# A change to a kernel

A Trainium2 kernel in Tile. Each change is traced through the code before it is run; then its result is given, and at the end why.

## The inputs

The reference program's inputs, by name, type and shape:

~~~text
L0_attn_a_x: float32 [4, 2048, 256]
L0_attn_a_Wq: float32 [256, 256]
L0_attn_a_bq: float32 [256]
L0_attn_a_Wk: float32 [256, 256]
L0_attn_a_bk: float32 [256]
L0_attn_a_Wv: float32 [256, 256]
L0_attn_a_bv: float32 [256]
L0_attn_a_weights: float32 [16, 16, 16]
L0_attn_b_Wq_w: float32 [256, 256]
L0_attn_b_Wq_b: float32 [256]
L0_attn_b_Wk_w: float32 [256, 256]
L0_attn_b_Wk_b: float32 [256]
L0_attn_b_Wv_w: float32 [256, 256]
L0_attn_b_Wv_b: float32 [256]
L0_attn_b_Wo_w: float32 [256, 256]
L0_attn_b_Wo_b: float32 [256]
L0_attn_b_Ww_w: float32 [16, 256]
L0_attn_b_Ww_b: float32 [16]
L0_attn_b_Wr_w: float32 [16, 256]
L0_attn_b_Wr_b: float32 [16]
L0_ffn_w_gate: float32 [704, 256]
L0_ffn_w_up: float32 [704, 256]
L0_ffn_w_down: float32 [256, 704]
~~~

## The kernel

This version passes the check below.

~~~python
import math
from contextlib import ExitStack
import concourse.bass as bass
import concourse.tile as tile
from concourse import mybir
from concourse.masks import make_identity
from concourse._compat import with_exitstack
F32 = mybir.dt.float32
I32 = mybir.dt.int32
AF = mybir.ActivationFunctionType
ALU = mybir.AluOpType
AX = mybir.AxisListType
PSUM = bass.MemoryType.PSUM
P = 128
D = 256
NH = 16
HD = 16
BLK = 16
FF = 704
HF = FF // 2
HC = [(0, 128), (128, 128), (256, 96)]
HP = 384
LN_EPS = 1e-5
EXP_BITS = 0x7F800000
MAGIC = 1.5 * 2.0**22
BELOW = 1.0 - 2.0**-21
def blocks(ap, n=BLK):
    return ap.rearrange("p (g e) -> p g e", e=n)
def over_blocks(ap, n=BLK):
    return ap.unsqueeze(2).to_broadcast([ap.shape[0], ap.shape[1], n])
@with_exitstack
def kernel_body(
    ctx: ExitStack,
    tc: tile.TileContext,
    x: bass.AP,
    a_wqT: bass.AP,
    a_wkT: bass.AP,
    a_wvT: bass.AP,
    a_wq: bass.AP,
    a_wk: bass.AP,
    a_bq: bass.AP,
    a_bk: bass.AP,
    a_bv: bass.AP,
    a_mapT: bass.AP,
    b_wqT: bass.AP,
    b_wkT: bass.AP,
    b_wvT: bass.AP,
    b_wwT: bass.AP,
    b_wrT: bass.AP,
    b_woT: bass.AP,
    b_bq: bass.AP,
    b_bk: bass.AP,
    b_bv: bass.AP,
    b_bw: bass.AP,
    b_br: bass.AP,
    b_bo: bass.AP,
    w_gate: bass.AP,
    w_up: bass.AP,
    w_down: bass.AP,
    out: bass.AP,
):
    nc = tc.nc
    S, NB, _ = x.shape
    NJ = NB // P
    GT = S * P
    KC = D // P
    NV = D + 2 * NH
    wp = ctx.enter_context(tc.tile_pool(name="w", bufs=1))
    xp = ctx.enter_context(tc.tile_pool(name="x", bufs=8))
    small = ctx.enter_context(tc.tile_pool(name="small", bufs=4))
    fp = ctx.enter_context(tc.tile_pool(name="f", bufs=2))
    ps = ctx.enter_context(tc.tile_pool(name="ps", bufs=2, space=PSUM))
    def one(shape, name, pool=wp, dtype=F32):
        return pool.tile(shape, dtype, tag=name, name=name)
    def ps_mm(name):
        return ps.tile([P, 512], F32, tag="mm", name=name, bufs=4)
    def ps_tp(name):
        return ps.tile([P, 512], F32, tag="tp", name=name, bufs=2)
    def ps_side(name):
        return ps.tile([P, 512], F32, tag="side", name=name, bufs=2)
    def group_tile(name):
        return fp.tile([P, S, D], F32, tag="tok", name=name, bufs=4)
    def turned_tile(name):
        return fp.tile([P, KC, GT], F32, tag="turned", name=name, bufs=6)
    ident = one([P, P], "ident")
    make_identity(nc, ident)
    nhalf = one([P, S], "nhalf")
    nc.gpsimd.memset(nhalf, -0.5)
    xj = {}
    def load_x(j, name):
        xj[j] = xp.tile([P, S, D], F32, tag="x", name=f"{name}{j}")
        nc.sync.dma_start(
            xj[j], x[:, j * P : (j + 1) * P, :].rearrange("s p d -> p s d")
        )
    def load_wT(dst, src):
        nc.scalar.dma_start(dst, src.rearrange("(c p) n -> p c n", p=P))
    def load_row(dst, src):
        nc.scalar.dma_start(dst, src.unsqueeze(0).to_broadcast([P, src.shape[0]]))
    wgT = one([P, KC, FF], "wgT")
    wuT = one([P, KC, FF], "wuT")
    wdT = one([P, 6, D], "wdT")
    wvz = one([P, KC, 2 * D], "wvz")
    bvz = one([P, 2 * D], "bvz")
    wqkB = one([P, KC, 2 * D], "wqkB")
    wvgB = one([P, KC, NV], "wvgB")
    woB = one([P, KC, D], "woB")
    bqkB = one([P, 2 * D], "bqkB")
    bvgB = one([P, NV], "bvgB")
    boB = one([P, D], "boB")
    lb = one([P, 1], "lb")
    hqs = [one([P, 2, HP], f"hq{i}", fp) for i in range(3)]
    for hq in hqs:
        nc.gpsimd.memset(hq[:, :, HF:], 0.0)
    norms = {}
    def new_norm(key, pool=small, bufs=6):
        kw = dict(bufs=bufs) if pool is small else {}
        tag = "" if pool is small else f"{key[0]}{key[1]}"
        mv = pool.tile([P, S, 2], F32, tag="mv" + tag, name=f"mv_{key[0]}{key[1]}", **kw)
        rstd = pool.tile([P, S], F32, tag="rstd" + tag, name=f"rstd_{key[0]}{key[1]}", **kw)
        norms[key] = mv, rstd
    def take_stats(key, xs, s):
        bn = small.tile([P, 6], F32, tag="bn", name=f"bn_{key[0]}{key[1]}_{s}")
        nc.vector.bn_stats(bn, xs)
        nc.vector.bn_aggr(norms[key][0][:, s, :], bn)
    def take_rstd(key):
        mv, y = norms[key]
        v = small.tile([P, S], F32, tag="vare", name=f"vare_{key[0]}{key[1]}")
        t = small.tile([P, S], F32, tag="newt", name=f"newt_{key[0]}{key[1]}")
        nc.gpsimd.tensor_scalar(v, mv[:, :, 1], 1.0, LN_EPS, ALU.mult, ALU.add)
        nc.gpsimd.tensor_tensor(y, v, nhalf, ALU.pow)
        nc.gpsimd.tensor_mul(t, y, y)
        nc.gpsimd.tensor_mul(t, t, v)
        nc.gpsimd.tensor_scalar(t, t, -0.5, 1.5, ALU.mult, ALU.add)
        nc.gpsimd.tensor_mul(y, y, t)
    def normalize(dst, key, j):
        mv, rstd = norms[key]
        for s in range(S):
            nc.vector.tensor_scalar(
                dst[:, s, :],
                xj[j][:, s, :],
                mv[:, s, 0:1],
                rstd[:, s : s + 1],
                ALU.subtract,
                ALU.mult,
            )
    def transpose_group(dst, src, name):
        for c in range(KC):
            tp = ps_tp(f"{name}_{c}")
            for s in range(S):
                nc.tensor.transpose(
                    tp[:, s * P : (s + 1) * P], src[:, s, c * P : (c + 1) * P], ident
                )
            nc.scalar.copy(dst[:, c, :], tp)
    def quantize(pool, src, dst, p, n, name, wide=1024):
        g = n // BLK
        amax = pool.tile([P, wide // BLK], F32, tag="amax", name=f"amax_{name}")[:p, :g]
        sc = pool.tile([P, wide // BLK], F32, tag="sc", name=f"sc_{name}")[:p, :g]
        rs = pool.tile([P, wide // BLK], F32, tag="rs", name=f"rs_{name}")[:p, :g]
        a = pool.tile([P, wide], F32, tag="qa", name=f"qa_{name}")[:p, :n]
        m = pool.tile([P, wide], F32, tag="qm", name=f"qm_{name}")[:p, :n]
        nc.vector.tensor_reduce(
            amax, blocks(src), AX.X, ALU.max, apply_absolute_value=True
        )
        nc.vector.tensor_scalar(sc, amax, 1.0 / 6.0, 1e-12, ALU.mult, ALU.max)
        nc.vector.reciprocal(rs, sc)
        nc.vector.scalar_tensor_tensor(
            blocks(a), blocks(src), BELOW, over_blocks(rs), ALU.mult, ALU.mult
        )
        nc.vector.tensor_scalar(
            m.bitcast(I32), a.bitcast(I32), EXP_BITS, None, ALU.bitwise_and
        )
        nc.vector.tensor_scalar(m, m, 1.0, MAGIC, ALU.max, ALU.mult)
        nc.vector.tensor_add(a, a, m)
        nc.vector.tensor_sub(a, a, m)
        scb = over_blocks(sc)
        a = blocks(a)
        if len(dst.shape) == 4:
            a = a.rearrange("p (h g) e -> p h g e", h=dst.shape[1])
            scb = scb.rearrange("p (h g) e -> p h g e", h=dst.shape[1])
        nc.gpsimd.tensor_mul(dst, a, scb)
    def prepare_ffn(pool):
        R = FF // 8
        for w, wT, name in ((w_gate, wgT, "g"), (w_up, wuT, "u")):
            for i in range(4):
                raw = pool.tile([P, FF], F32, tag="wraw", name=f"w{name}{i}")[:R, : 2 * D]
                nc.gpsimd.dma_start(
                    raw.rearrange("p (t k) -> p t k", t=2),
                    w[2 * R * i : 2 * R * (i + 1), :].rearrange("(t p) k -> p t k", p=R),
                )
                wq = pool.tile([P, FF], F32, tag="wq", name=f"wq{name}{i}")[:R, : 2 * D]
                quantize(fp, raw, blocks(wq), R, 2 * D, f"w{name}{i}")
                tp = ps_tp(f"tpw{name}{i}")
                for c in range(KC):
                    for t in range(2):
                        nc.tensor.transpose(
                            tp[:, (2 * c + t) * R : (2 * c + t + 1) * R],
                            wq[:, t * D + c * P : t * D + (c + 1) * P],
                            ident[:R, :R],
                        )
                nc.scalar.copy(
                    wT[:, :, 2 * R * i : 2 * R * (i + 1)],
                    tp[:, : 4 * R].rearrange("p (c n) -> p c n", c=2),
                )
        for i in range(2):
            raw = pool.tile([P, FF], F32, tag="wraw", name=f"wd{i}")
            nc.gpsimd.dma_start(raw, w_down[i * P : (i + 1) * P, :])
            wq = pool.tile([P, FF], F32, tag="wq", name=f"wqd{i}")
            quantize(fp, raw, blocks(wq), P, FF, f"wd{i}")
            for h in range(2):
                tp = ps_tp(f"tpwd{i}{h}")
                for c, (at, n) in enumerate(HC):
                    nc.tensor.transpose(
                        tp[:n, c * P : (c + 1) * P],
                        wq[:, h * HF + at : h * HF + at + n],
                        ident,
                    )
                nc.scalar.copy(
                    wdT[:, 3 * h : 3 * h + 2, i * P : (i + 1) * P],
                    tp[:, : 2 * P].rearrange("p (c n) -> p c n", c=2),
                )
                n = HC[2][1]
                nc.scalar.copy(
                    wdT[:n, 3 * h + 2, i * P : (i + 1) * P], tp[:n, 2 * P : 3 * P]
                )
    def attention_a_sums():
        with tc.tile_pool(name="a1", bufs=1) as ap1:
            wqkA = one([P, KC, 2 * D], "wqkA", ap1)
            for j in range(NJ):
                load_x(j, "xa")
                if j == 0:
                    load_wT(wqkA[:, :, :D], a_wqT)
                    load_wT(wqkA[:, :, D:], a_wkT)
            bcol = one([P, 4], "bcol", ap1)
            nc.scalar.dma_start(bcol[:, 0:2], a_bq.rearrange("(c p) -> p c", p=P))
            nc.scalar.dma_start(bcol[:, 2:4], a_bk.rearrange("(c p) -> p c", p=P))
            wnat = one([P, 2, KC, D], "wnat", ap1)
            load_wT(wnat[:, 0], a_wq)
            load_wT(wnat[:, 1], a_wk)
            mapT = one([P, KC, P], "mapT", ap1)
            nc.gpsimd.memset(mapT, 0.0)
            for h in range(NH):
                o = (h % 8) * HD
                nc.gpsimd.dma_start(mapT[o : o + HD, h // 8, o : o + HD], a_mapT[h])
            load_wT(wvz[:, :, :D], a_wvT)
            load_row(bvz[:, :D], a_bv)
            load_wT(wqkB[:, :, :D], b_wqT)
            load_wT(wqkB[:, :, D:], b_wkT)
            load_wT(wvgB[:, :, :D], b_wvT)
            load_wT(wvgB[:, :, D : D + NH], b_wwT)
            load_wT(wvgB[:, :, D + NH :], b_wrT)
            load_wT(woB, b_woT)
            load_row(bqkB[:, :D], b_bq)
            load_row(bqkB[:, D:], b_bk)
            load_row(bvgB[:, :D], b_bv)
            load_row(bvgB[:, D : D + NH], b_bw)
            load_row(bvgB[:, D + NH :], b_br)
            load_row(boB, b_bo)
            ones = one([P, P], "ones", ap1)
            nc.gpsimd.memset(ones, 1.0)
            grow = one([P, 2 * D], "grow", ap1)
            load_row(grow[:, :D], a_bq)
            load_row(grow[:, D:], a_bk)
            xna = [one([P, S, D + 1], f"xna{i}", ap1) for i in range(2)]
            for t in xna:
                nc.gpsimd.memset(t[:, :, D:], 1.0)
            gram = [ps_side(f"gram{c}") for c in range(KC)]
            for j in range(NJ):
                new_norm(("a", j), wp)
                for s in range(S):
                    take_stats(("a", j), xj[j][:, s, :], s)
                take_rstd(("a", j))
                xn = xna[j % 2]
                normalize(xn[:, :, :D], ("a", j), j)
                for s in range(S):
                    edge = dict(start=(j + s == 0), stop=(j == NJ - 1 and s == S - 1))
                    for c in range(KC):
                        nc.tensor.matmul(
                            gram[c][:, : D + 1 - c * P],
                            xn[:, s, c * P : (c + 1) * P],
                            xn[:, s, c * P :],
                            **edge,
                        )
            prepare_ffn(ap1)
            g00 = one([P, P], "g00", ap1)
            nc.vector.tensor_copy(g00, gram[0][:, :P])
            g01 = one([P, P], "g01", ap1)
            nc.vector.tensor_scalar_mul(g01, gram[0][:, P:D], 2.0)
            g11 = one([P, P], "g11", ap1)
            nc.vector.tensor_copy(g11, gram[1][:, :P])
            sums = one([P, KC], "sums", ap1)
            nc.vector.tensor_scalar_mul(sums[:, 0:1], gram[0][:, D : D + 1], 2.0)
            nc.vector.tensor_scalar_mul(sums[:, 1:2], gram[1][:, P : P + 1], 2.0)
            prod = one([P, KC, 2 * D], "prod", ap1)
            for c in range(KC):
                mm = ps_mm(f"gw{c}")
                if c == 0:
                    nc.tensor.matmul(mm, g00, wqkA[:, 0, :], start=True, stop=True)
                else:
                    nc.tensor.matmul(mm, g01, wqkA[:, 0, :], start=True, stop=False)
                    nc.tensor.matmul(mm, g11, wqkA[:, 1, :], start=False, stop=True)
                nc.vector.scalar_tensor_tensor(
                    prod[:, c, :], grow, sums[:, c : c + 1], mm, ALU.mult, ALU.add
                )
            nc.vector.tensor_mul(prod, prod, wqkA)
            part = one([P, 2], "part", ap1)
            nc.vector.tensor_reduce(
                part, prod.rearrange("p c (t m) -> p t c m", t=2), AX.XY, ALU.add
            )
            tot = ps_mm("tot")
            nc.tensor.matmul(tot[:, 0:2], ones, part, start=True, stop=True)
            nc.vector.tensor_mul(grow, grow, grow)
            ssq = one([P, 2], "ssq", ap1)
            nc.vector.tensor_reduce(
                ssq, grow.rearrange("p (t m) -> p t m", t=2), AX.X, ALU.add
            )
            nc.vector.scalar_tensor_tensor(
                ssq, ssq, float(NJ * S * P), tot[:, 0:2], ALU.mult, ALU.add
            )
            rn = one([P, 2], "rn", ap1)
            nc.scalar.activation(rn, ssq, AF.Sqrt)
            nc.vector.reciprocal(rn, rn)
            nc.vector.tensor_mul(ssq, ssq, rn)
            nc.vector.tensor_mul(ssq, ssq, rn)
            nc.vector.tensor_reduce(lb, ssq, AX.X, ALU.add)
            nc.vector.tensor_scalar(
                lb, lb, -0.5, -math.log(HD), ALU.mult, ALU.add
            )
            bmat = one([P, 4, P], "bmat", ap1)
            nc.vector.tensor_copy(bmat, bcol.unsqueeze(2).to_broadcast([P, 4, P]))
            def fold(dst, lhs):
                for t in range(2):
                    mm = ps_mm(f"fold{t}")
                    for c in range(KC):
                        nc.tensor.matmul(
                            mm[:, c * P : (c + 1) * P],
                            lhs(t, c),
                            mapT[:, c, :],
                            start=True,
                            stop=True,
                        )
                    if t == 0:
                        nc.vector.tensor_scalar_mul(dst, mm[:, :D], rn[:, 0:1])
                    else:
                        nc.vector.scalar_tensor_tensor(
                            dst, mm[:, :D], rn[:, 1:2], dst, ALU.mult, ALU.add
                        )
            for e in range(KC):
                fold(wvz[:, e, D:], lambda t, c: wnat[:, t, c, e * P : (e + 1) * P])
            fold(bvz[:, D:], lambda t, c: bmat[:, 2 * t + c, :])
    def attention_a(j):
        xnT = turned_tile(f"xnT{j}")
        def begin():
            load_x(j, "x")
            xn = group_tile(f"xnA{j}")
            normalize(xn, ("a", j), j)
            transpose_group(xnT, xn, f"tpA{j}")
            new_norm(("f1", j))
        def half(h):
            vz = fp.tile([P, 2, 2 * D], F32, tag="vz", name=f"vz{j}_{h}")
            for i in range(2):
                s = 2 * h + i
                mm = ps_side(f"vzp{j}_{s}")
                for c in range(KC):
                    nc.tensor.matmul(
                        mm,
                        xnT[:, c, s * P : (s + 1) * P],
                        wvz[:, c, :],
                        start=(c == 0),
                        stop=(c == KC - 1),
                    )
                nc.vector.tensor_add(vz[:, i, :], mm, bvz)
            e = fp.tile([P, 2, D], F32, tag="e", name=f"e{j}_{h}")
            nc.scalar.activation(e, vz[:, :, D:], AF.Exp, bias=lb)
            st = small.tile([P, 2 * NH], F32, tag="st", name=f"st{j}_{h}")
            nc.vector.tensor_reduce(
                st, e.rearrange("p i (n m) -> p (i n) m", m=HD), AX.X, ALU.add
            )
            rst = small.tile([P, 2 * NH], F32, tag="rst", name=f"rst{j}_{h}")
            nc.vector.reciprocal(rst, st)
            def by_head(ap):
                return ap.rearrange("p i (n m) -> p i n m", m=HD)
            def heads(ap):
                return over_blocks(ap).rearrange("p (i n) m -> p i n m", i=2)
            nc.gpsimd.tensor_mul(by_head(e), by_head(vz[:, :, :D]), heads(st))
            nc.gpsimd.tensor_mul(by_head(e), by_head(e), heads(rst))
            xs = xj[j][:, 2 * h : 2 * h + 2, :]
            nc.vector.tensor_add(xs, xs, e)
            for i in range(2):
                take_stats(("f1", j), xj[j][:, 2 * h + i, :], 2 * h + i)
        return [begin, lambda: half(0), lambda: half(1)]
    xqT = {}
    def ffn_in(k, j):
        key = (f"f{k}", j)
        def begin():
            take_rstd(key)
            xn = group_tile(f"xn{k}_{j}")
            normalize(xn, key, j)
            xq = group_tile(f"xq{k}_{j}")
            quantize(
                fp,
                xn.rearrange("p s d -> p (s d)"),
                blocks(xq.rearrange("p s d -> p (s d)")),
                P,
                S * D,
                f"x{k}_{j}",
            )
            xqT[key] = turned_tile(f"xqT{k}_{j}")
            transpose_group(xqT[key], xq, f"tpF{k}_{j}")
            if k == 1:
                new_norm(("b", j))
        return [begin]
    n_hidden = [0]
    def ffn(k, j, s):
        key = (f"f{k}", j)
        tag = f"{k}_{j}_{s}"
        hq = hqs[n_hidden[0] % 3]
        n_hidden[0] += 1
        h = fp.tile([P, FF], F32, tag="h", name=f"h{tag}")
        for half in range(2):
            cols = slice(half * HF, (half + 1) * HF)
            g = ps_mm(f"g{tag}_{half}")
            u = ps_mm(f"u{tag}_{half}")
            for c in range(KC):
                lhs = xqT[key][:, c, s * P : (s + 1) * P]
                edge = dict(start=(c == 0), stop=(c == KC - 1))
                nc.tensor.matmul(g[:, :HF], lhs, wgT[:, c, cols], **edge)
                nc.tensor.matmul(u[:, :HF], lhs, wuT[:, c, cols], **edge)
            sil = fp.tile([P, HF], F32, tag="sil", name=f"sil{tag}_{half}")
            nc.scalar.activation(sil, g[:, :HF], AF.Silu)
            nc.vector.tensor_mul(h[:, cols], sil, u[:, :HF])
        quantize(
            fp,
            h,
            hq[:, :, :HF].rearrange("p h (g e) -> p h g e", e=BLK),
            P,
            FF,
            f"h{tag}",
        )
        def project_out():
            hqT = fp.tile([P, 6, P], F32, tag="hqT", name=f"hqT{tag}")
            for half in range(2):
                tp = ps_tp(f"tph{tag}_{half}")
                for c in range(3):
                    nc.tensor.transpose(
                        tp[:, c * P : (c + 1) * P],
                        hq[:, half, c * P : (c + 1) * P],
                        ident,
                    )
                nc.scalar.copy(
                    hqT[:, 3 * half : 3 * half + 3, :],
                    tp[:, :HP].rearrange("p (c n) -> p c n", c=3),
                )
            o = ps_side(f"o{tag}")
            for i in range(6):
                n = HC[i % 3][1]
                nc.tensor.matmul(
                    o[:, :D], hqT[:n, i, :], wdT[:n, i, :], start=(i == 0), stop=(i == 5)
                )
            xs = xj[j][:, s, :]
            nc.vector.tensor_add(xs, xs, o[:, :D])
            if k == 2:
                nc.sync.dma_start(out[s, j * P : (j + 1) * P, :], xs)
            else:
                take_stats(("b", j), xs, s)
        return project_out
    def attention_b(j):
        key = ("b", j)
        xT = {}
        def begin():
            take_rstd(key)
            xn = group_tile(f"xnB{j}")
            normalize(xn, key, j)
            nc.gpsimd.tensor_add(
                xj[j], xj[j], boB.unsqueeze(1).to_broadcast([P, S, D])
            )
            xT[0] = turned_tile(f"xTB{j}")
            transpose_group(xT[0], xn, f"tpB{j}")
            xT["qk"] = bp.tile([P, S, 2 * D], F32, tag="qk", name=f"qk{j}", bufs=1)
            xT["vg"] = bp.tile([P, S, NV], F32, tag="vg", name=f"vg{j}")
            new_norm(("f2", j))
        def project_in(s):
            a, b = ps_side(f"qkp{j}_{s}"), ps_side(f"vgp{j}_{s}")
            for m, w in ((a, wqkB), (b[:, :NV], wvgB)):
                for c in range(KC):
                    nc.tensor.matmul(
                        m,
                        xT[0][:, c, s * P : (s + 1) * P],
                        w[:, c, :],
                        start=(c == 0),
                        stop=(c == KC - 1),
                    )
            nc.vector.tensor_add(xT["qk"][:, s, :], a, bqkB)
            nc.vector.tensor_add(xT["vg"][:, s, :], b[:, :NV], bvgB)
        def norms_and_gates():
            q2 = xT["qk"].rearrange("p s f -> p (s f)")
            n2 = S * 2 * NH
            ss = bp.tile([P, n2], F32, tag="ss", name=f"ss{j}")
            for i in range(2):
                half = slice(i * S * D, (i + 1) * S * D)
                sq = bp.tile([P, S * D], F32, tag="pp", name=f"sqB{j}_{i}", bufs=3)
                nc.scalar.activation(sq, q2[:, half], AF.Square)
                nc.vector.tensor_reduce(
                    ss[:, i * n2 // 2 : (i + 1) * n2 // 2], blocks(sq), AX.X, ALU.add
                )
            nc.vector.tensor_scalar_max(ss, ss, 1e-24)
            rn = bp.tile([P, n2], F32, tag="rnB", name=f"rnB{j}")
            nc.scalar.activation(rn, ss, AF.Sqrt)
            nc.vector.reciprocal(rn, rn)
            nc.gpsimd.tensor_mul(blocks(q2), blocks(q2), over_blocks(rn))
            xT["gate"] = bp.tile([P, S, 2 * NH], F32, tag="gate", name=f"gate{j}")
            nc.scalar.activation(xT["gate"], xT["vg"][:, :, D:], AF.Sigmoid)
            xT["sc"] = bp.tile([P, S, S * NH], F32, tag="scB", name=f"scB{j}")
            xT["ob"] = group_tile(f"ob{j}")
        def scores(s):
            qk, sc, gate = xT["qk"], xT["sc"], xT["gate"]
            pr = bp.tile([P, S, D], F32, tag="pp", name=f"pr{j}_{s}", bufs=3)
            nc.vector.tensor_mul(
                pr, qk[:, s : s + 1, :D].to_broadcast([P, S, D]), qk[:, :, D:]
            )
            nc.vector.tensor_reduce(
                sc[:, s, :], pr.rearrange("p s (n e) -> p (s n) e", e=HD), AX.X, ALU.add
            )
            scs = sc[:, s, :].rearrange("p (t n) -> p t n", n=NH)
            nc.gpsimd.tensor_mul(scs, scs, gate[:, :, :NH])
            nc.gpsimd.tensor_mul(
                scs, scs, gate[:, s : s + 1, NH:].to_broadcast([P, S, NH])
            )
        def mix(s):
            pv = bp.tile([P, S, D], F32, tag="pp", name=f"pv{j}_{s}", bufs=3)
            nc.gpsimd.tensor_mul(
                pv.rearrange("p t (n e) -> p t n e", e=HD),
                xT["vg"][:, :, :D].rearrange("p t (n e) -> p t n e", e=HD),
                over_blocks(xT["sc"][:, s, :]).rearrange("p (t n) e -> p t n e", n=NH),
            )
            nc.vector.tensor_reduce(
                xT["ob"][:, s, :], pv.rearrange("p t f -> p f t"), AX.X, ALU.add
            )
        def project_out():
            oT = turned_tile(f"oT{j}")
            transpose_group(oT, xT["ob"], f"tpO{j}")
            for s in range(S):
                o = ps_side(f"oB{j}_{s}")
                for c in range(KC):
                    nc.tensor.matmul(
                        o[:, :D],
                        oT[:, c, s * P : (s + 1) * P],
                        woB[:, c, :],
                        start=(c == 0),
                        stop=(c == KC - 1),
                    )
                xs = xj[j][:, s, :]
                nc.vector.tensor_add(xs, xs, o[:, :D])
                take_stats(("f2", j), xs, s)
        return [
            begin,
            *(lambda s=s: project_in(s) for s in range(S)),
            norms_and_gates,
            *(lambda s=s: scores(s) for s in range(S)),
            *(lambda s=s: mix(s) for s in range(S)),
            project_out,
        ]
    pending = []
    attention_a_sums()
    bp = ctx.enter_context(tc.tile_pool(name="b", bufs=2))
    for j in range(-2, NJ + 3):
        sides = []
        for stage, i in (
            (attention_a, j + 2),
            (lambda i: ffn_in(1, i), j + 1),
            (lambda i: ffn_in(2, i), j - 2),
            (attention_b, j - 1),
        ):
            if 0 <= i < NJ:
                sides.append(stage(i))
        tiles = [
            (k, i, s)
            for s in range(S)
            for k, i in ((1, j), (2, j - 3))
            if 0 <= i < NJ
        ]
        pieces = [
            (n / len(side), piece) for side in sides for n, piece in enumerate(side)
        ]
        pieces.sort(key=lambda p: p[0])
        for t, tile_of in enumerate(tiles):
            rest = ffn(*tile_of)
            if pending:
                pending.pop()()
            pending.append(rest)
            while pieces and pieces[0][0] * len(tiles) <= t:
                pieces.pop(0)[1]()
        for _, piece in pieces:
            piece()
    pending.pop()()
_A, _B, _F = "L0_attn_a_", "L0_attn_b_", "L0_ffn_"
_INS = [
    (_A + "x", (0, 1, 2)),
    (_A + "Wq", (1, 0)),
    (_A + "Wk", (1, 0)),
    (_A + "Wv", (1, 0)),
    (_A + "Wq", (0, 1)),
    (_A + "Wk", (0, 1)),
    (_A + "bq", (0,)),
    (_A + "bk", (0,)),
    (_A + "bv", (0,)),
    (_A + "weights", (0, 2, 1)),
    (_B + "Wq_w", (1, 0)),
    (_B + "Wk_w", (1, 0)),
    (_B + "Wv_w", (1, 0)),
    (_B + "Ww_w", (1, 0)),
    (_B + "Wr_w", (1, 0)),
    (_B + "Wo_w", (1, 0)),
    (_B + "Wq_b", (0,)),
    (_B + "Wk_b", (0,)),
    (_B + "Wv_b", (0,)),
    (_B + "Ww_b", (0,)),
    (_B + "Wr_b", (0,)),
    (_B + "Wo_b", (0,)),
    (_F + "w_gate", (0, 1)),
    (_F + "w_up", (0, 1)),
    (_F + "w_down", (0, 1)),
]
def kernel(**inputs):
    import numpy as _np
    import concourse.bacc as _bacc
    import concourse.tile as _tile
    from concourse import mybir as _mybir
    from concourse.bass_utils import run_bass_kernel_spmd as _run
    nc = _bacc.Bacc("TRN2", target_bir_lowering=False, num_devices=1)
    arrays, args = {}, []
    for i, (name, axes) in enumerate(_INS):
        a = _np.ascontiguousarray(_np.transpose(_np.asarray(inputs[name]), axes))
        key = f"in_{i}_{name}_dram"
        arrays[key] = a
        args.append(
            nc.dram_tensor(key, a.shape, _mybir.dt.from_np(a.dtype), kind="ExternalInput").ap()
        )
    shape = _np.shape(inputs["L0_attn_a_x"])
    args.append(nc.dram_tensor("out_0_dram", shape, F32, kind="ExternalOutput").ap())
    with _tile.TileContext(nc) as tc:
        kernel_body(tc, *args)
    r = _run(nc, [arrays], core_ids=[0])
    return r.results[0]["out_0_dram"]
~~~

## The check

Each version is built for the chip and then run in the instruction-level simulator with its race detector on. The run must end, and the outputs must be finite and agree with the reference within bounds. A version can fail by a data race, a semaphore race, a deadlock, NaN or inf, wrong values, a read of memory that it has not written, or a refusal by the build. The simulator fills memory that was never written with NaN and refuses most reads of bytes that still belong to an earlier tile. Tile gives a tile its slot at its first write; tiles of one tag take their slots in the order in which the code first writes them, while other ready work may be reordered; a deadlock over slots is found when the kernel is built.

## Change 1, to the kernel above

~~~diff
--- before.py
+++ after.py
@@ -6,7 +6,7 @@
 from concourse.masks import make_identity
 from concourse._compat import with_exitstack
 F32 = mybir.dt.float32
-I32 = mybir.dt.int32
+BF16 = mybir.dt.bfloat16
 AF = mybir.ActivationFunctionType
 ALU = mybir.AluOpType
 AX = mybir.AxisListType
@@ -18,11 +18,11 @@
 BLK = 16
 FF = 704
 HF = FF // 2
-HC = [(0, 128), (128, 128), (256, 96)]
-HP = 384
+FB = FF // BLK
+HC = [(i * 128, min(128, FF - i * 128)) for i in range(6)]
 LN_EPS = 1e-5
-EXP_BITS = 0x7F800000
-MAGIC = 1.5 * 2.0**22
+UP = 2.0**22
+FLOOR = 2.0**22 + 2.0
 BELOW = 1.0 - 2.0**-21
 def blocks(ap, n=BLK):
     return ap.rearrange("p (g e) -> p g e", e=n)
@@ -76,14 +76,18 @@
         return ps.tile([P, 512], F32, tag="mm", name=name, bufs=4)
     def ps_tp(name):
         return ps.tile([P, 512], F32, tag="tp", name=name, bufs=2)
+    def ps_grid(name, n):
+        return ps.tile([P, n], BF16, tag="tp", name=name, bufs=2)
     def ps_side(name):
         return ps.tile([P, 512], F32, tag="side", name=name, bufs=2)
     def group_tile(name):
-        return fp.tile([P, S, D], F32, tag="tok", name=name, bufs=4)
+        return fp.tile([P, S, D], F32, tag="tok", name=name, bufs=3)
     def turned_tile(name):
         return fp.tile([P, KC, GT], F32, tag="turned", name=name, bufs=6)
     ident = one([P, P], "ident")
     make_identity(nc, ident)
+    ident16 = one([P, P], "ident16", dtype=BF16)
+    nc.vector.tensor_copy(ident16, ident)
     nhalf = one([P, S], "nhalf")
     nc.gpsimd.memset(nhalf, -0.5)
     xj = {}
@@ -108,9 +112,6 @@
     bvgB = one([P, NV], "bvgB")
     boB = one([P, D], "boB")
     lb = one([P, 1], "lb")
-    hqs = [one([P, 2, HP], f"hq{i}", fp) for i in range(3)]
-    for hq in hqs:
-        nc.gpsimd.memset(hq[:, :, HF:], 0.0)
     norms = {}
     def new_norm(key, pool=small, bufs=6):
         kw = dict(bufs=bufs) if pool is small else {}
@@ -151,33 +152,35 @@
                     tp[:, s * P : (s + 1) * P], src[:, s, c * P : (c + 1) * P], ident
                 )
             nc.scalar.copy(dst[:, c, :], tp)
-    def quantize(pool, src, dst, p, n, name, wide=1024):
+    def to_blocks(src, p, n, name, wide):
         g = n // BLK
-        amax = pool.tile([P, wide // BLK], F32, tag="amax", name=f"amax_{name}")[:p, :g]
-        sc = pool.tile([P, wide // BLK], F32, tag="sc", name=f"sc_{name}")[:p, :g]
-        rs = pool.tile([P, wide // BLK], F32, tag="rs", name=f"rs_{name}")[:p, :g]
-        a = pool.tile([P, wide], F32, tag="qa", name=f"qa_{name}")[:p, :n]
-        m = pool.tile([P, wide], F32, tag="qm", name=f"qm_{name}")[:p, :n]
+        tag = f"{wide}"
+        amax = fp.tile([P, wide // BLK], F32, tag="amax" + tag, name=f"amax_{name}")[:p, :g]
+        sc = fp.tile([P, wide // BLK], F32, tag="sc" + tag, name=f"sc_{name}")[:p, :g]
+        rs = fp.tile([P, wide // BLK], F32, tag="rs" + tag, name=f"rs_{name}")[:p, :g]
+        a = fp.tile([P, wide], F32, tag="qa" + tag, name=f"qa_{name}")[:p, :n]
+        m = fp.tile([P, wide], BF16, tag="qm" + tag, name=f"qm_{name}")[:p, :n]
         nc.vector.tensor_reduce(
             amax, blocks(src), AX.X, ALU.max, apply_absolute_value=True
         )
         nc.vector.tensor_scalar(sc, amax, 1.0 / 6.0, 1e-12, ALU.mult, ALU.max)
         nc.vector.reciprocal(rs, sc)
         nc.vector.scalar_tensor_tensor(
-            blocks(a), blocks(src), BELOW, over_blocks(rs), ALU.mult, ALU.mult
+            blocks(a), blocks(src), -BELOW, over_blocks(rs), ALU.mult, ALU.mult
         )
-        nc.vector.tensor_scalar(
-            m.bitcast(I32), a.bitcast(I32), EXP_BITS, None, ALU.bitwise_and
+        nc.scalar.activation(m, a, AF.Abs, scale=UP)
+        return sc, a, m
+    def to_grid(dst, a, m):
+        nc.vector.scalar_tensor_tensor(a, m, FLOOR, a, ALU.max, ALU.add)
+        nc.vector.scalar_tensor_tensor(dst, m, FLOOR, a, ALU.max, ALU.subtract)
+    def quantize(src, dst, p, n, name):
+        sc, a, m = to_blocks(src, p, n, name, 1024)
+        to_grid(a, a, m)
+        nc.gpsimd.tensor_mul(blocks(dst), blocks(a), over_blocks(sc))
+    def spread(dst, src):
+        nc.sync.dma_start(
+            dst, src.unsqueeze(1).to_broadcast([src.shape[0], BLK, src.shape[1]])
         )
-        nc.vector.tensor_scalar(m, m, 1.0, MAGIC, ALU.max, ALU.mult)
-        nc.vector.tensor_add(a, a, m)
-        nc.vector.tensor_sub(a, a, m)
-        scb = over_blocks(sc)
-        a = blocks(a)
-        if len(dst.shape) == 4:
-            a = a.rearrange("p (h g) e -> p h g e", h=dst.shape[1])
-            scb = scb.rearrange("p (h g) e -> p h g e", h=dst.shape[1])
-        nc.gpsimd.tensor_mul(dst, a, scb)
     def prepare_ffn(pool):
         R = FF // 8
         for w, wT, name in ((w_gate, wgT, "g"), (w_up, wuT, "u")):
@@ -188,7 +191,7 @@
                     w[2 * R * i : 2 * R * (i + 1), :].rearrange("(t p) k -> p t k", p=R),
                 )
                 wq = pool.tile([P, FF], F32, tag="wq", name=f"wq{name}{i}")[:R, : 2 * D]
-                quantize(fp, raw, blocks(wq), R, 2 * D, f"w{name}{i}")
+                quantize(raw, wq, R, 2 * D, f"w{name}{i}")
                 tp = ps_tp(f"tpw{name}{i}")
                 for c in range(KC):
                     for t in range(2):
@@ -205,23 +208,21 @@
             raw = pool.tile([P, FF], F32, tag="wraw", name=f"wd{i}")
             nc.gpsimd.dma_start(raw, w_down[i * P : (i + 1) * P, :])
             wq = pool.tile([P, FF], F32, tag="wq", name=f"wqd{i}")
-            quantize(fp, raw, blocks(wq), P, FF, f"wd{i}")
+            quantize(raw, wq, P, FF, f"wd{i}")
             for h in range(2):
                 tp = ps_tp(f"tpwd{i}{h}")
-                for c, (at, n) in enumerate(HC):
+                for c in range(3):
+                    at, n = HC[3 * h + c]
                     nc.tensor.transpose(
-                        tp[:n, c * P : (c + 1) * P],
-                        wq[:, h * HF + at : h * HF + at + n],
-                        ident,
+                        tp[:n, c * P : (c + 1) * P], wq[:, at : at + n], ident
                     )
+                full = 3 - h
                 nc.scalar.copy(
-                    wdT[:, 3 * h : 3 * h + 2, i * P : (i + 1) * P],
-                    tp[:, : 2 * P].rearrange("p (c n) -> p c n", c=2),
-                )
-                n = HC[2][1]
-                nc.scalar.copy(
-                    wdT[:n, 3 * h + 2, i * P : (i + 1) * P], tp[:n, 2 * P : 3 * P]
-                )
+                    wdT[:, 3 * h : 3 * h + full, i * P : (i + 1) * P],
+                    tp[:, : full * P].rearrange("p (c n) -> p c n", c=full),
+                )
+            n = HC[5][1]
+            nc.scalar.copy(wdT[:n, 5, i * P : (i + 1) * P], tp[:n, 2 * P : 3 * P])
     def attention_a_sums():
         with tc.tile_pool(name="a1", bufs=1) as ap1:
             wqkA = one([P, KC, 2 * D], "wqkA", ap1)
@@ -391,68 +392,90 @@
     xqT = {}
     def ffn_in(k, j):
         key = (f"f{k}", j)
+        got = {}
         def begin():
             take_rstd(key)
             xn = group_tile(f"xn{k}_{j}")
             normalize(xn, key, j)
-            xq = group_tile(f"xq{k}_{j}")
-            quantize(
-                fp,
-                xn.rearrange("p s d -> p (s d)"),
-                blocks(xq.rearrange("p s d -> p (s d)")),
-                P,
-                S * D,
-                f"x{k}_{j}",
-            )
-            xqT[key] = turned_tile(f"xqT{k}_{j}")
-            transpose_group(xqT[key], xq, f"tpF{k}_{j}")
+            got["q"] = to_blocks(
+                xn.rearrange("p s d -> p (s d)"), P, S * D, f"x{k}_{j}", 1024
+            )
             if k == 1:
                 new_norm(("b", j))
-        return [begin]
-    n_hidden = [0]
+        def scales():
+            sc = got["q"][0].rearrange("p (s g) -> p s g", s=S)
+            g = D // BLK
+            tp = ps_side(f"tpsx{k}_{j}")
+            for s in range(S):
+                nc.tensor.transpose(tp[:g, s * P : (s + 1) * P], sc[:, s, :], ident)
+            scT = fp.tile([g, GT], F32, tag="scTx", name=f"scTx{k}_{j}")
+            nc.scalar.copy(scT, tp[:g])
+            got["sc"] = turned_tile(f"scx{k}_{j}")
+            for c in range(KC):
+                spread(got["sc"][:, c, :], scT[c * g // KC : (c + 1) * g // KC, :])
+        def end():
+            _, a, m = got["q"]
+            xq = fp.tile([P, S, D], BF16, tag="xq", name=f"xq{k}_{j}")
+            to_grid(xq.rearrange("p s d -> p (s d)"), a, m)
+            tp = ps_grid(f"tpF{k}_{j}", KC * GT)
+            for c in range(KC):
+                for s in range(S):
+                    nc.tensor.transpose(
+                        tp[:, c * GT + s * P : c * GT + (s + 1) * P],
+                        xq[:, s, c * P : (c + 1) * P],
+                        ident16,
+                    )
+            xqT[key] = got["sc"]
+            nc.vector.tensor_mul(
+                xqT[key], tp.rearrange("p (c n) -> p c n", c=KC), got["sc"]
+            )
+        return [begin, scales, end]
     def ffn(k, j, s):
         key = (f"f{k}", j)
         tag = f"{k}_{j}_{s}"
-        hq = hqs[n_hidden[0] % 3]
-        n_hidden[0] += 1
-        h = fp.tile([P, FF], F32, tag="h", name=f"h{tag}")
-        for half in range(2):
-            cols = slice(half * HF, (half + 1) * HF)
-            g = ps_mm(f"g{tag}_{half}")
-            u = ps_mm(f"u{tag}_{half}")
-            for c in range(KC):
-                lhs = xqT[key][:, c, s * P : (s + 1) * P]
-                edge = dict(start=(c == 0), stop=(c == KC - 1))
-                nc.tensor.matmul(g[:, :HF], lhs, wgT[:, c, cols], **edge)
-                nc.tensor.matmul(u[:, :HF], lhs, wuT[:, c, cols], **edge)
-            sil = fp.tile([P, HF], F32, tag="sil", name=f"sil{tag}_{half}")
-            nc.scalar.activation(sil, g[:, :HF], AF.Silu)
-            nc.vector.tensor_mul(h[:, cols], sil, u[:, :HF])
-        quantize(
-            fp,
-            h,
-            hq[:, :, :HF].rearrange("p h (g e) -> p h g e", e=BLK),
-            P,
-            FF,
-            f"h{tag}",
-        )
+        got = {}
+        def hidden():
+            h = fp.tile([P, FF], F32, tag="h", name=f"h{tag}")
+            for half in range(2):
+                cols = slice(half * HF, (half + 1) * HF)
+                g = ps_mm(f"g{tag}_{half}")
+                u = ps_mm(f"u{tag}_{half}")
+                for c in range(KC):
+                    lhs = xqT[key][:, c, s * P : (s + 1) * P]
+                    edge = dict(start=(c == 0), stop=(c == KC - 1))
+                    nc.tensor.matmul(g[:, :HF], lhs, wgT[:, c, cols], **edge)
+                    nc.tensor.matmul(u[:, :HF], lhs, wuT[:, c, cols], **edge)
+                sil = fp.tile([P, HF], F32, tag="sil", name=f"sil{tag}_{half}")
+                nc.scalar.activation(sil, g[:, :HF], AF.Silu)
+                nc.vector.tensor_mul(h[:, cols], sil, u[:, :HF])
+            got["q"] = to_blocks(h, P, FF, f"h{tag}", FF)
+        def grid():
+            sc, a, m = got["q"]
+            tp = ps_side(f"tps{tag}")
+            nc.tensor.transpose(tp[:FB, :P], sc, ident)
+            scT = fp.tile([FB, P], F32, tag="scTh", name=f"scTh{tag}")
+            nc.scalar.copy(scT, tp[:FB, :P])
+            got["sc"] = fp.tile([P, 6, P], F32, tag="hqT", name=f"hqT{tag}", bufs=3)
+            for i, (at, n) in enumerate(HC):
+                spread(got["sc"][:n, i, :], scT[at // BLK : (at + n) // BLK, :])
+            got["hq"] = fp.tile([P, FF], BF16, tag="hq", name=f"hq{tag}")
+            to_grid(got["hq"], a, m)
         def project_out():
-            hqT = fp.tile([P, 6, P], F32, tag="hqT", name=f"hqT{tag}")
-            for half in range(2):
-                tp = ps_tp(f"tph{tag}_{half}")
-                for c in range(3):
-                    nc.tensor.transpose(
-                        tp[:, c * P : (c + 1) * P],
-                        hq[:, half, c * P : (c + 1) * P],
-                        ident,
-                    )
-                nc.scalar.copy(
-                    hqT[:, 3 * half : 3 * half + 3, :],
-                    tp[:, :HP].rearrange("p (c n) -> p c n", c=3),
-                )
+            hqT = got["sc"]
+            tp = ps_grid(f"tph{tag}", 6 * P)
+            for i, (at, n) in enumerate(HC):
+                nc.tensor.transpose(
+                    tp[:n, i * P : (i + 1) * P], got["hq"][:, at : at + n], ident16
+                )
+            nc.vector.tensor_mul(
+                hqT[:, :5, :],
+                tp[:, : 5 * P].rearrange("p (c n) -> p c n", c=5),
+                hqT[:, :5, :],
+            )
+            n = HC[5][1]
+            nc.vector.tensor_mul(hqT[:n, 5, :], tp[:n, 5 * P :], hqT[:n, 5, :])
             o = ps_side(f"o{tag}")
-            for i in range(6):
-                n = HC[i % 3][1]
+            for i, (_, n) in enumerate(HC):
                 nc.tensor.matmul(
                     o[:, :D], hqT[:n, i, :], wdT[:n, i, :], start=(i == 0), stop=(i == 5)
                 )
@@ -462,7 +485,7 @@
                 nc.sync.dma_start(out[s, j * P : (j + 1) * P, :], xs)
             else:
                 take_stats(("b", j), xs, s)
-        return project_out
+        return [hidden, grid, project_out]
     def attention_b(j):
         key = ("b", j)
         xT = {}
@@ -583,15 +606,18 @@
         ]
         pieces.sort(key=lambda p: p[0])
         for t, tile_of in enumerate(tiles):
-            rest = ffn(*tile_of)
-            if pending:
-                pending.pop()()
-            pending.append(rest)
+            pending.append(ffn(*tile_of))
+            for parts in reversed(pending):
+                parts.pop(0)()
+            pending[:] = [parts for parts in pending if parts]
             while pieces and pieces[0][0] * len(tiles) <= t:
                 pieces.pop(0)[1]()
         for _, piece in pieces:
             piece()
-    pending.pop()()
+    while pending:
+        for parts in reversed(pending):
+            parts.pop(0)()
+        pending[:] = [parts for parts in pending if parts]
 _A, _B, _F = "L0_attn_a_", "L0_attn_b_", "L0_ffn_"
 _INS = [
     (_A + "x", (0, 1, 2)),
~~~

### Trace

1. Hunks in order.
 - Constants: `I32`, `EXP_BITS`, `MAGIC` go. `BF16`, `FB`=44, `UP`, `FLOOR` come. `HC` is now six chunks, 5×128 and 64.
 - `ps_grid`: bf16 PSUM tile in tag "tp". "tok" drops from 4 to 3 buffers. `ident16` is new. `hqs` and its memsets are removed.
 - `quantize` is split into `to_blocks` (tags suffixed by width) and `to_grid`. `spread` is a broadcasting DMA.
 - `prepare_ffn`: w_down is chunked by the new `HC`.
 - `ffn_in` becomes `begin`, `scales`, `end`.
 - `ffn` becomes `hidden`, `grid`, `project_out`, with "hqT" at 3 buffers.
 - The main loop pops one part from every pending tile, and the tail drains them.

2. Rounding. Is the grid still 0, .5, 1, 1.5, 2, 3, 4, 6? `a` is now -x/scale, and `m` is 2^22·|a| in bf16. For |a|=0.7, max gives 4194306 with ulp 0.5. The sum is 4194305.3 → 4194305.5, and the difference is 0.5; nearest is right. For |a|=2.3, m is about 2.3·2^22, with ulp 1, giving 2. For |a|=4.99999, ulp is 2, giving 4, as before. At |a| near 2, m may be exactly 2^23; the sum lies at ulp 0.5 or 1 and yields 2 either way. The sign flip cancels in `ALU.subtract`. The grid values are exact in bf16. The values hold.

3. `to_grid(a, a, m)` writes the tile it reads, element for element, from SBUF. `a` and `m` both cover partitions from 0, so no quadrant mismatch arises.

4. PSUM tiles. S is 4, since `tp` of 512 columns is copied to GT=S·128. `ps_grid(…, KC * GT)` is 1024 bf16 = 2048 bytes, one bank; `6 * P` is 1536 bytes. Banks total 4+2+2=8. The Trainium skill's PSUM page says a 2-byte transpose writes aligned pairs correctly at unit step and even length; every piece is 128 wide at a multiple of 128. Input, identity and output are all bf16. Only one PSUM input enters each `tensor_mul`.

5. `HC` against `wdT`: h=0 copies chunks 0–2, and h=1 copies 3–4 with `full` = 2. The line `wdT[:n, 5, ...]` takes 64 rows from the h=1 `tp`. `hqT[:n, i]` and `wdT[:n, i]` read the same rows. The old zero padding has no reader left.

6. `spread`: source [8,16,512] with a zero step, destination [128,512]. Element counts match (65536), and dim 0 alone steps partitions on each side. Row g lands on partitions 16g..16g+15, as the chunk needs. The last chunk uses rows 40..43 for 64 partitions. The shapes differ in rank; whether the builder accepts that is not printed, and the Trainium skill does not say.

7. Space, in bytes per partition. Weights and biases: 512+16+5632+5632+6144+4096+2048+4096+2304+2048+2048+1152+1024+4 = 36756, plus `ident16` 256. x: 32768. Small tiles: about 1500. f: tok 12288, turned 24576, qa/qm/amax/sc/rs at 1024 = 13824, at 704 = 9504, vz 8192, e 4096, h 5632, sil 2816, hqT 9216, scTx 4096, scTh 1024, xq 4096, hq 2816, total 102176. b: 8192+9216+1024+12288+1024+1024+2048 = 34816. The sum is 208272 against about 212,800 usable, leaving about 4,500 for padding and the per-`j` norms of "a". It appears to fit unless NJ is large.

8. Slots. "qa1024" has two buffers, held from `begin` to `end` by at most k=1 and k=2. "qa704": `hidden(t)` takes one while t-1 holds the other, which `grid(t-1)` frees. "turned": two current, two next, xnT and xTB make six; oT comes after xnT and xTB are done. "hqT" at three covers two live tiles. No slot cycle shows.

9. Main loop. At tile t the order is `hidden(t)`, `grid(t-1)`, `project_out(t-2)`; before the change it was ffn(t), then `project_out(t-1)`. Does any piece need a tile that now finishes one trip later? `attention_b(j)` `begin` calls `take_rstd(("b", j))`, which reads `mv[:, :, 1]` for all four s. Its writer is `take_stats(("b", j), xs, s)` in `project_out`.

10. Middle trip, both kinds of tile present: the iteration's list ends (1,j,3), (2,j-3,3). At t=0 of the next iteration, `project_out` runs for the second last, (1,j,3), just before `begin`. That case is in order.

11. First trips. In iteration j=0, `(2, j - 3)` fails `0 <= i`, so tiles are (1,0,0)…(1,0,3). At t=3: hidden(3), grid(2), out(1). Pending is [out(2)], [grid(3), out(3)]. In iteration j=1, t=0: hidden(1,1,0), grid(1,0,3), out(1,0,2). Then `pieces[0][0] * len(tiles) <= t` is 0<=0, so `attention_b(0)` `begin` is emitted. `project_out` of (1,0,3) is emitted only at t=1. If NJ were 1, the piece loop would run `begin` still earlier.

12. What is in `mv[:, 3, :]` then? `new_norm(("b", 0))` only calls `pool.tile`. Out 0..2 wrote rows s=0..2, and nothing wrote s=3. Tag "mv" has six buffers in `small`; the earlier users are ("f1",0), ("f1",1) and perhaps ("f1",2), so ("b",0) has a fresh slot. `small` was opened before "a1", so no scratch wrote those bytes. They still hold the NaN fill. Dependencies follow code order, so the later `take_stats` becomes a write after the read and does not repair it.

13. `nc.gpsimd.tensor_scalar(v, mv[:, :, 1], ...)` takes NaN for s=3, `pow` keeps it, and `normalize` writes NaN into `xn[:, 3, :]`. `xj[0][:, 3]` is also read without its FFN term, a finite error of its own. The same happens for j=1 and j=2.

14. Ranking. The premature `take_rstd(("b", 0))` is certain on every schedule, because it is fixed by emission order. The rank mismatch in `spread` and the tight space are only possible. The unwritten bytes are NaN-filled rather than refused, so the likely symptom is NaN on the way through `attention_b(0)`; a report as an unwritten read is the near alternative.

Verdict before the run: it produces NaN or inf (chance of passing: 6 in 100).

### Result

The version read memory that it had not written, or went out of bounds.

~~~text
RuntimeError: Attempt to read data for sbuf tensor mv_b0_1130 (id: 282) accessed memory that's partially uninitialized
~~~

## Trying a fix

Steps 11 to 13: `mv_b0_1130` is the tile `mv_b0` of `("b", 0)`, partly unwritten when `take_rstd` reads it. The repair must hold side pieces until `project_out` of (1, 0, 3) is emitted, hence past t=0, in every such iteration.

~~~diff
--- before.py
+++ after.py
@@ -611,5 +611,5 @@
                 parts.pop(0)()
             pending[:] = [parts for parts in pending if parts]
-            while pieces and pieces[0][0] * len(tiles) <= t:
+            while t > 0 and pieces and pieces[0][0] * len(tiles) <= t:
                 pieces.pop(0)[1]()
         for _, piece in pieces:
~~~

With four tiles, the previous iteration's last `project_out` comes at t=1, before the pieces; with eight, the k=1 one comes at t=0. This assumes NJ is at least 3, so that each `attention_b` iteration has tiles. The piece order is unchanged and no tile is added, so a new slot cycle or space overrun is unlikely. What remains is a fault hidden behind the early read, in `spread` or the later bf16 path. Chance of passing: 85 in 100.

The patched version passed the check.

The run bears out the order and, by passing, the space and the `spread` shapes. The patched version was not run on a chip. The patch cures the early read but orders more than needed: `t > 0` also delays the `attention_a` and `ffn_in` pieces, giving up their place at t=0. The forecast's "with eight, the k=1 one comes at t=0" holds where the previous iteration has eight tiles. In j=3 the previous one has only four, so `project_out` of (1,2,3) comes at t=1, and the gate covers that case too.

## Why change 1 failed

The deciding rule is that Tile takes dependencies in the order in which the code emits the instructions, so a read emitted before its writer does not wait for it. Before the change, `project_out(t-1)` finished the previous iteration's last tile at t=0, ahead of every piece.

A chip would be harmed (not run): the statistics for s=3 would come from stale SBUF bytes.

The trace in hindsight. The cause was reached, but the predicted symptom was not the one reported. Step 11 decided it, by running the first trips; steps 9, 10 and 12 hold and support it.

Step 14 is false in "NaN-filled rather than refused": the simulator refused the read. Consequently step 13's NaN passing through `pow` into `xn` was never reached. Its "The same happens for j=1 and j=2" holds for the early read when NJ is at least 3, but not for the NaN at j=2: by then the six buffers of "mv" are in their second round. Neither case was run.

The result settles two doubts: the build accepted the rank difference in `spread` from step 6, and the space of step 7 fitted; its sum of 208272 bytes takes the small tiles as 1500, where a recount gives 1536 and 208308 in all. The patched version keeps both.

To carry over. When a software pipeline gains a stage, recount which tile's last stage has been emitted at the moment each consumer is emitted. Do this especially in the first iterations, where no interleaved second tile kind hides the extra trip of delay.
